# A change to a kernel

A Trainium2 kernel in raw Bass. Each change is traced through the code before it is run; then its result is given, and at the end why.

## The inputs

The reference program's inputs, by name, type and shape:

~~~text
x: float32 [16, 128, 256]
ctx_1024: float32 [16, 128, 256]
g_xattn: float32 [1]
g_ffn: float32 [1]
L0_xattn_ln_g: float32 [256]
L0_xattn_ln_b: float32 [256]
L0_xattn_cln_g: float32 [256]
L0_xattn_cln_b: float32 [256]
L0_xattn_Wq: float32 [256, 1024]
L0_xattn_Wkv: float32 [256, 128]
L0_xattn_Wo: float32 [1024, 256]
L0_xattn_Wff1: float32 [256, 2048]
L0_xattn_Wff2: float32 [1024, 256]
L0_ffn_gate_w: float32 [8, 256]
L0_ffn_up_w: float32 [8, 256, 256]
L0_ffn_up_b: float32 [8, 256]
L0_ffn_down_w: float32 [8, 256, 256]
L0_ffn_down_b: float32 [8, 256]
L0_ffn_sh_up_w: float32 [256, 256]
L0_ffn_sh_up_b: float32 [256]
L0_ffn_sh_down_w: float32 [256, 256]
L0_ffn_sh_down_b: float32 [256]
~~~

## The kernel

This version passes the check below. Parts that the changes do not touch are left out, as marked.

~~~python
from contextlib import ExitStack
import numpy as np
import concourse.bass as bass
from concourse import mybir
F32 = mybir.dt.float32
F32R = mybir.dt.float32r
I32 = mybir.dt.int32
ALU = mybir.AluOpType
ACT = mybir.ActivationFunctionType
AX = mybir.AxisListType
P = 128
NB, D = 16, 256
H, DH = 16, 64
FF = 1024
NE, HID = 8, 256
KT = D // P
NG = NB // 2
GT = 2 * P
NU = 8
NFF = FF // P
EPS = 1e-5
NEWTON = 3
LN_STEPS = 9 + 3 * NEWTON
# ... lines 24 to 38 left out
def ln_base(call):
    return call * LN_STEPS
# ... lines 41 to 50 left out
NPOS = NE + 1
STEPS = 4
ST = 4 * P
TPS = ST // P
NTS = NB - 2
NCH = 2 * NTS
TILES = NCH + NE - 1
WINDOW = 4
NWIN = (TILES + 1) // WINDOW
SHIFT = 3
assert (TILES - 3) % WINDOW == 0
TCOLS = TILES + TILES % 2
BACK_ORDER = [(3 * i + t, c) for i in range(3) for t, c in ((0, 0), (1, 0), (0, 1), (1, 1), (2, 0), (2, 1))]
BACK_ORDER += [(t, c) for ts in ((9, 10), (11, 12), (13,)) for c in range(2) for t in ts]
WAVE = NTS
USE_LT = 0
USE_DOWN = [1, 4, 6, 8]
USE_RANK = 3
USE_DENSE = 10
def program(nc, x, ctx_in, g_xattn, g_ffn, ln_g, ln_b, cln_g, cln_b, Wq, Wkv, Wo, Wff1, Wff2,
            gate_w, up_w, up_b, down_w, down_b, sh_up_w, sh_up_b, sh_down_w, sh_down_b, out):
    stack = ExitStack()
    with stack:
        def sb(name, shape, dt=F32):
            return stack.enter_context(nc.sbuf_tensor(name, shape, dt))
        def sem(name):
            return stack.enter_context(nc.semaphore(name))
        weights = sb("weights", [P, 20 * 1024], F32R)
        wq_t = weights[:, 0:4096].rearrange("p (a n) -> p a n", a=4)
# ... lines 80 to 82 left out
        wf1_t = weights[:, 4096:12288].rearrange("p (a k n) -> p a k n", a=2, k=KT)
        wf1 = [wf1_t[:, 0], wf1_t[:, 1]]
        wf2, wo = [[weights[:, at + 2048 * a:at + 2048 * (a + 1)].rearrange("p (k n) -> p k n", n=D) for a in range(2)]
                   for at in (12288, 16384)]
        gw = [sb("gw_h", [P, KT, P], F32R), sb("gw_l", [P, KT, P], F32R)]
# ... lines 88 to 90 left out
        all_rows = sb("all_rows", [32 + NE + 1, D])
# ... lines 92 to 95 left out
        xs = sb("xs", [P, NB, D])
        ct = sb("ct", [P, 2, D])
        xn = sb("xn", [P, 4, D])
# ... lines 99 to 103 left out
        oT = [acts[:, 4096 + D * i:4096 + D * (i + 1)].rearrange("p (k n) -> p k n", k=2) for i in (0, 1)]
        q_t = sb("q_t", [P, 2, H // 2, GT], F32R)
        q = [q_t[:, 0], q_t[:, 1]]
        kz = [sb("kz_h", [P, 2, 2, P], F32R), sb("kz_l", [P, 2, 2, P], F32R)]
        vv = [sb("vv_h", [P, 2, P], F32R), sb("vv_l", [P, 2, P], F32R)]
        pr = sb("pr", [P, 2, 4, P])
        nmax = sb("nmax", [P, 2, 4])
        den = sb("den", [P, 2, 4])
        rden = sb("rden", [P, 2, 4])
        th = sb("th", [P, GT])
        u1 = sb("u1", [P, GT])
        uf = sb("uf", [P, GT])
        bn = sb("bn", [P, 6, 6])
        mean = sb("mean", [P, 6])
        var = sb("var", [P, 6])
        rt = sb("rt", [P, 6])
        ry = sb("ry", [P, 6])
        xmT_t = sb("xmT_t", [P, 2 * KT, NB * P], F32R)
        xmT = [xmT_t[:, 0:KT], xmT_t[:, KT:2 * KT]]
        spare = sb("spare", [P, NB * P])
        lgT = spare[0:NE, :]
        rio = sb("rio", [P, NB, NE])
        bias = sb("bias", [P, KT, 1])
        g1 = sb("g1", [P, NB])
        g2 = sb("g2", [P, NB])
        g3 = sb("g3", [P, NB])
        lg, ga = [t.rearrange("p (t e) -> p t e", t=NB) for t in (th[:, 0:P], th[:, P:2 * P])]
        gb, oh1 = [t.rearrange("p (t e) -> p t e", t=NB) for t in (u1[:, 0:P], u1[:, P:2 * P])]
        comb = uf[:, 0:NPOS * NB].rearrange("p (c t) -> p c t", c=NPOS)
# ... lines 133 to 139 stand in the diff
        shared_brow, brow = acts[:, 0:D], acts[:, D:D + 2 * NE * D]
        ones, before = vv[0][:, 0, :], vv[0][:, 1, :]
        consts = tf.rearrange("p k n -> p (k n)")
        iota_lo, iota_tile = consts[:, 0:P], consts[:, P:P + 40]
        token = consts[:, 168:168 + NTS]
        slot_token = consts[:, 192:192 + TILES].bitcast(I32)
        token_slot = consts[:, 240:240 + NCH].bitcast(I32)
        window = consts[0:1, 272:272 + NWIN].bitcast(I32)
# ... lines 148 to 157 stand in the diff
        hsT = [wkk, wv]
        ys = stage[:, 0, :].rearrange("p (s n) -> p s n", s=4)
        last_lgT = all_rows[0:NE, :]
        hh = q_t.rearrange("p a m n -> p (a m n)").rearrange("p (s a m n) -> p s a m n", s=2, a=2, m=KT)
        hf = xn.rearrange("p a n -> p (a n)").rearrange("p (m n) -> p m n", m=KT)
        norm_rows = nc.dram_tensor("norm_rows", (NTS * P, D), F32).ap()
        slot_rows = nc.dram_tensor("slot_rows", (TILES * P, D), F32).ap()
        bias_rows = nc.dram_tensor("bias_rows", (2, 2 * NE + 1, D), F32).ap()
        bank = [stack.enter_context(nc.psum_tensor(f"bank{i}", [P, 512], F32)) for i in range(8)]
        sc_ps, t_ps, pv_ps, out_ps, mix_ps = bank[0:2], bank[2], bank[3], bank[4], bank[5:8]
        up_ps, dn_ps = bank[0:4], [*bank[5:8], bank[4]]
        rows_in = sem("rows_in")
        gates_loaded = sem("gates_loaded")
        dbrow_in = sem("dbrow_in")
        x_in = [sem(f"x_in{g}") for g in range(NG)]
        ctx_loaded = sem("ctx_loaded")
        stage_full = [sem(f"stage_full{i}") for i in range(NSTAGE)]
        kv_hi_done = sem("kv_hi_done")
        chunk_hi_done = sem("chunk_hi_done")
        chunk_split_done = [sem(f"chunk_split_done{n}") for n in range(NCA)]
        ring_hi_done = sem("ring_hi_done")
        ring_ready = sem("ring_ready")
        ident_done = sem("ident_done")
        rio_done = sem("rio_done")
        zeros_done = sem("zeros_done")
        cols_filled = sem("cols_filled")
        cols_done = sem("cols_done")
        gw_done = sem("gw_done")
# ... lines 186 to 191 left out
        x1norm_done = sem("x1norm_done")
# ... lines 193 to 207 left out
        oh_done = sem("oh_done")
        o_ready = sem("o_ready")
        wo_done = sem("wo_done")
        tanh_done = sem("tanh_done")
        u1_done = sem("u1_done")
        uh_done = sem("uh_done")
        u_ready = sem("u_ready")
        ff2_done = sem("ff2_done")
        x1_done = sem("x1_done")
        xmh_done = sem("xmh_done")
        link_done = sem("link_done")
        shifted_done = sem("shifted_done")
        gexp_done = sem("gexp_done")
        bias_done = sem("bias_done")
        comb_done = sem("comb_done")
        bias_split = sem("bias_split")
        bias_stored = sem("bias_stored")
        shared_zeroed = sem("shared_zeroed")
        shared_brow_in = sem("shared_brow_in")
        brow_zeroed = sem("brow_zeroed")
        brow_in = sem("brow_in")
        rows_stored = sem("rows_stored")
        sort_consts = sem("sort_consts")
# ... lines 231 to 236 stand in the diff
        gathered = [sem(f"gathered{i}") for i in range(4)]
        gT_filled = sem("gT_filled")
        xgh_done = sem("xgh_done")
        xg_ready = sem("xg_ready")
        tile_up_filled = sem("tile_up_filled")
        tile_silu_done = sem("tile_silu_done")
        hT_filled = sem("hT_filled")
        hTh_done = sem("hTh_done")
        hT_ready = sem("hT_ready")
        tile_down_filled = sem("tile_down_filled")
        y_copied = sem("y_copied")
        y_stored = [sem(f"y_stored{i}") for i in range(4)]
        back_in = [sem(f"back_in{i}") for i in range(3)]
        back_added = sem("back_added")
        up_filled = sem("up_filled")
        silu_done = sem("silu_done")
        hh_done = sem("hh_done")
        h_ready = sem("h_ready")
        dn_filled = sem("dn_filled")
        dn_freed = sem("dn_freed")
        written = sem("written")
        block = stack.enter_context(nc.Block())
        def buffer(n):
            if n < NCA:
                i = n % NSTAGE
                return (stage[:, i, :] if i < 2 else spare[:, (i - 2) * 1024:(i - 1) * 1024]), i
            i = (n - NCA) % 4
            return (stage[:, i, :] if i < 2 else pr.rearrange("p s h n -> p (s h n)") if i == 2
                    else spare[:, 1024:2048]), i
        def tile_loop(eng, step):
            for t in range(-2, WINDOW + 2):
                step(t, t % 4, None)
            with eng.Fori(1, (TILES - 3) // WINDOW - 1) as i:
                for j in range(WINDOW):
                    step(i * WINDOW + (2 + j), (2 + j) % 4, (i, j))
            for t in range(TILES - 1 - WINDOW, TILES + 2):
                step(t, t % 4, None)
        def runs(t):
            return not isinstance(t, int) or 0 <= t < TILES
        def back(n):
            if n < 24:
                return xmT_t[:, n // 6, (n % 6) * D:(n % 6 + 1) * D].bitcast(F32)
# ... lines 279 to 320 left out
        def _(sp):
# ... lines 322 to 324 left out
            def load_ctx(g):
                if g > 0:
                    sp.wait_ge(cnorm_done, g)
                sp.dma_start(ct[:, :, :], ctx_in[2 * g:2 * g + 2].rearrange("b p d -> p b d")
# ... lines 329 to 343 left out
            for g in range(2, NG):
# ... lines 345 to 353 left out
            for g in range(NG - 1):
                sp.wait_ge(x1norm_done, g + 1)
                sp.dma_start(norm_rows[g * GT:(g + 1) * GT].rearrange("(b p) d -> p b d", p=P), xn[:, 0:2, :]
                             ).then_inc(rows_stored, 16)
                if g + 3 < NG:
# ... lines 359 to 364 left out
            sp.wait_ge(pT_filled, NG * NU)
            load_chunk(NCA + 2)
            sp.wait_ge(dn_filled, USE_LT + 1)
            for c in range(3, NPOS):
                load_chunk(NCA + c)
            sp.wait_ge(brow_zeroed, 1)
            for a in range(2):
                sp.dma_start(brow[32 * a:32 * a + 1, :].bitcast(F32),
                             bias_rows[a, 0:2 * NE].rearrange("(o r) d -> o (r d)", o=1)).then_inc(brow_in, 16)
            for t in range(TILES):
# ... lines 375 to 384 left out
        def _(pool):
# ... lines 386 to 390 left out
            pool.dma_start(dbrow[1:NPOS, :], down_b).then_inc(dbrow_in, 16)
# ... lines 392 to 402 left out
            def expert_lo(c):
                src, dst = expert_split(c)
                pool.wait_ge(ring_hi_done, c + 1)
                for m in range(2):
                    done = pool.tensor_tensor(dst[:, 2 * m + 1], src[:, m], dst[:, 2 * m].bitcast(F32), ALU.subtract)
                done.then_inc(ring_ready, 1)
            def iteration(g, first=False, last=False):
                for s in range(NU):
                    u = g * NU + s
                    pool.wait_ge(rden_done, u + 1)
                    pool.tensor_tensor(pr[:, s % 2], pr[:, s % 2],
                                       rden[:, s % 2, :].unsqueeze(2).broadcast_to((P, 4, P)),
# ... lines 415 to 422 left out
                    if s == 6 and last:
                        expert_lo(0)
                    if first:
                        for n in CHUNK_SLOT.get(s, []):
                            split_lo(n)
                if not last:
                    transposed_lo(xnT, g * 2 + 4, xnT_ready)
            split_lo(2)
            split_lo(4)
            split_lo(5)
            iteration(0, first=True)
            with pool.Fori(1, NG - 1) as g:
                iteration(g)
            iteration(NG - 1, last=True)
            pool.wait_ge(xnT_ready, NG)
            pool.iota(iota_lo, [[1, P]], base=0, channel_multiplier=0, allow_small_or_imprecise_dtypes=True)
            pool.iota(iota_tile, [[1, 40]], base=0, channel_multiplier=0, allow_small_or_imprecise_dtypes=True)
            pool.iota(token, [[P, NTS]], base=0, channel_multiplier=1, allow_small_or_imprecise_dtypes=True
                      ).then_inc(sort_consts, 1)
            pool.wait_ge(pv_filled, NG * NU)
            pool.memset(ones.bitcast(F32), 1.0)
            pool.memset(before.bitcast(F32), 1.0).then_inc(sort_consts, 1)
            pool.wait_ge(sort_consts, 2)
            pool.affine_select(out=before, in_=before.bitcast(F32), compare_op=ALU.is_gt, fill=0.0,
                               base=0, pattern=[[1, P]], channel_multiplier=-1).then_inc(sort_consts, 1)
            for c in range(1, 5):
                expert_lo(c)
            pool.wait_ge(ff2_done, NG * NU)
            pool.wait_ge(wo_done, NG * NU)
            pool.memset(brow.bitcast(F32), 0.0).then_inc(brow_zeroed, 1)
            for c in range(5, NPOS):
                expert_lo(c)
            pool.wait_ge(rows_stored, 16 * (NG - 1))
            pool.wait_ge(sorted_done, 1)
            for t in range(TILES):
                if t >= 4:
                    pool.wait_ge(gT_filled, t - 3)
                pool.indirect_dma_start(rows_g[:, t % 4, :], None, norm_rows[:, :],
                                        bass.IndirectOffsetOnAxis(ap=slot_token[:, t:t + 1], axis=0)
                                        ).then_inc(gathered[t % 4], 16)
            pool.wait_ge(gT_filled, TILES)
            for i in range(4):
                pool.wait_ge(y_stored[i], 16 * len(range(i, TILES, 4)))
            for t in range(NTS):
                if t >= 3:
                    pool.wait_ge(back_in[t % 3], 32 * (t // 3))
                for c in range(2):
                    pool.indirect_dma_start(back(2 * t + c), None, slot_rows[:, :],
                                            bass.IndirectOffsetOnAxis(ap=token_slot[:, c * NTS + t:c * NTS + t + 1],
                                                                      axis=0)).then_inc(back_in[t % 3], 16)
        @block.scalar
        def _(act):
            for i, v in enumerate((ln_g, ln_b, cln_g, cln_b, sh_up_b)):
                act.dma_start(rows[i:i + 1, :], v.rearrange("(a n) -> a n", a=1)).then_inc(rows_in, 16)
            act.dma_start(rows[5:5 + NE, :], up_b).then_inc(rows_in, 16)
            act.dma_start(rows[5 + NE:NROW, :], gate_w).then_inc(rows_in, 16)
            for i, v in enumerate((g_xattn, g_ffn)):
                act.dma_start(gates_in[:, i:i + 1], v.rearrange("(a n) -> a n", a=1).broadcast_to((P, 1))
                              ).then_inc(gates_loaded, 16)
            def transposed_hi(name, g, first, last, dst):
                act.wait_ge(mix_freed, mix_index(name, g, first, last) + 1)
                act.activation(dst[:, :, :], tf[:, :, :], ACT.Copy).then_inc(tfh_done, 1)
            def keys_values_hi(g, first, last):
                b = mix_ps[mix_bank("K", g, first, last)]
                act.wait_ge(mix_filled, mix_index("K", g, first, last) + 1)
                for a in range(2):
                    r = slice(DH * a, DH * a + DH)
                    done = act.activation(kz[0][r, :, a, :], b[r, 0:GT].rearrange("p (b n) -> p b n", b=2),
                                          ACT.Copy, scale=DH ** -0.5)
# ... lines 492 to 496 left out
                act.activation(vv[0][:, :, :], halves(b, 2)[:, :, 0:P], ACT.Copy).then_inc(vh_done, 1)
            def queries_hi(pair, g, first, last):
                b = mix_ps[mix_bank(f"QP{pair}", g, first, last)]
                act.wait_ge(mix_filled, mix_index(f"QP{pair}", g, first, last) + 1)
                act.activation(q[0][:, 2 * pair:2 * pair + 2, :], halves(b, 2), ACT.Copy).then_inc(qh_done, 1)
            def attended_hi(u, very_first):
                act.wait_ge(pv_filled, u + 1)
                if not very_first:
                    act.wait_ge(wo_done, u)
                v = pv_ps[:, :].rearrange("p (m a n) -> p m a n", m=2, a=2)
                for a in range(2):
                    r = slice(DH * a, DH * a + DH)
                    done = act.activation(oT[0][r, :, :], v[r, :, a, :], ACT.Copy)
                done.then_inc(oh_done, 1)
            def probs_hi(u, very_first):
# ... lines 512 to 514 left out
                act.activation(pT[0][:, :], t_ps[:, :], ACT.Copy).then_inc(pTh_done, 1)
            def iteration(g, first=False, last=False):
                for s in range(NU + 2):
                    u = g * NU + s
                    if 1 <= s <= NU:
                        act.wait_ge(mix_freed, mix_index(f"FF{s - 1}", g, first, last) + 1)
                        if not (first and s < 3):
                            act.wait_ge(ff2_done, u - 2)
                        act.activation(uT[0][:, (s - 1) % 2, :], uf[:, :], ACT.Copy).then_inc(uh_done, 1)
# ... lines 524 to 550 left out
                    if s == 5 and not first:
                        act.wait_ge(mix_filled, mix_index("X1T", g, first, last) + 1)
                        act.activation(gates_in[:, 0:1], gates[:, 0:1], ACT.Copy)
                        x1_hi(g - 1, mix_ps[mix_bank("X1T", g, first, last)])
                    if s == 5 and last:
                        expert_hi(0)
# ... lines 557 to 563 left out
            def x1_hi(g, b):
                act.activation(xmT[0][:, :, bass.ds(g * GT, GT)], halves(b, KT), ACT.Copy).then_inc(xmh_done, 1)
            def expert_hi(c):
                src, dst = expert_split(c)
                landed(act, NCA + c)
                act.activation(dst[:, 0::2], src, ACT.Copy).then_inc(ring_hi_done, 1)
            def split_hi(n):
                src, hi, _ = chunk_split(n)
                landed(act, n)
                act.activation(hi, src, ACT.Copy).then_inc(chunk_hi_done, 1)
# ... lines 574 to 586 left out
            with act.Fori(1, NG - 1) as g:
                iteration(g)
            iteration(NG - 1, last=True)
            def up_bias(pos):
                act.activation(bias[:, :, :], cols[:, :, bass.ds(pos + 4, 1)], ACT.Copy).then_inc(bias_done, 1)
            def hidden_hi(step, parity, pos, n):
                act.wait_ge(bias_done, pos + 1)
                for m in range(KT):
                    act.wait_ge(up_filled, step * KT + (m + 1))
                    if not (isinstance(step, int) and step == 0):
                        act.wait_ge(h_ready, step * KT + (m - KT + 1))
                    act.activation(hf[:, m, 0:n], up_ps[2 * parity + m][:, 0:n], ACT.Silu,
                                   bias=bias[:, m, :]).then_inc(silu_done, 1)
                    act.wait_ge(silu_done, step * KT + (m + 1))
                    if m == 0:
                        if isinstance(step, int):
                            if step >= 2:
                                act.wait_ge(dn_filled, USE_DOWN[step - 2] + 2 if step < 6 else USE_DENSE + step - 5)
                        else:
                            act.wait_ge(dn_filled, step + (USE_DENSE - 5))
                    act.activation(hh[:, parity, 0, m, 0:n], hf[:, m, 0:n], ACT.Copy).then_inc(hh_done, 1)
            act.wait_ge(cols_done, 1)
            up_bias(0)
            expert_hi(1)
            expert_hi(2)
            act.wait_ge(shifted_done, 1)
            act.activation(ga[:, 0:NTS, :], gb[:, 0:NTS, :], ACT.Exp).then_inc(gexp_done, 1)
            act.wait_ge(rows_stored, 16 * (NG - 1))
            hidden_hi(0, 0, 0, ST)
            hidden_hi(1, 1, 0, ST)
            expert_hi(3)
            hidden_hi(2, 0, 0, ST)
            act.wait_ge(wo_done, NG * NU)
            for c in range(4, NPOS):
                expert_hi(c)
            act.wait_ge(last_filled, 1)
            act.wait_ge(bias_stored, 16 * 6)
            x1_hi(NG - 1, bank[2])
            def tile_step(t, c, loop):
                if runs(t):
                    act.wait_ge(tile_up_filled, t + 1)
                    if not (isinstance(t, int) and t < 2):
                        act.wait_ge(hT_filled, t - 1)
                    act.activation(hs[:, c % 2, :], bank[2 + c % 2][:, 0:HID], ACT.Silu).then_inc(tile_silu_done, 1)
                if runs(t + 2):
                    act.wait_ge(gT_filled, t + 3)
                    act.activation(xg[0][:, c % 2], halves(bank[c % 2], 4)[:, 0:2, :], ACT.Copy).then_inc(xgh_done, 1)
                if loop is None and t == TILES - 5:
                    act.wait_ge(shifted_done, 2)
                    act.activation(ga[:, NTS:NB, :], gb[:, NTS:NB, :], ACT.Exp).then_inc(gexp_done, 1)
                if runs(t - 1):
                    act.wait_ge(hT_filled, t)
                    if not (isinstance(t, int) and t < 3):
                        act.wait_ge(tile_down_filled, t - 2)
                    act.activation(hsT[0][(c + 1) % 2][:, :, :], halves(bank[4 + (c + 1) % 2], 4)[:, 0:2, :], ACT.Copy
                                   ).then_inc(hTh_done, 1)
            tile_loop(act, tile_step)
            hidden_hi(3, 1, 0, ST)
            up_bias(1)
            hidden_hi(STEPS, 0, 1, GT)
            up_bias(2)
# ... lines 648 to 653 left out
        def _(dve):
            def norm_step(call, k, lo, hi, g_ctx, g_x, g_x1, after):
# ... lines 656 to 661 left out
                if k < 3:
                    tiles = [None if g_ctx is None else [ct[:, i, :] for i in range(2)],
                             None if g_x is None else x_tiles(g_x), None if g_x1 is None else x_tiles(g_x1)][k]
# ... lines 665 to 676 left out
                elif k == 5:
                    done = dve.scalar_tensor_tensor(var[:, c], rt[:, c], D / 4.0, var[:, c], ALU.mult, ALU.add)
                elif k == 6:
                    dve.tensor_scalar(mean[:, c], mean[:, c], 0.5, None, ALU.mult)
                    for at, a, b in ((slice(0, 2), 1.0, EPS), (slice(2, 4), 1.0 + EPS, EPS * EPS), (slice(4, 6), 1.0, EPS)):
                        if lo <= at.start < hi:
                            done = dve.tensor_scalar(var[:, at], var[:, at], a / D, b, ALU.mult, ALU.add)
# ... lines 684 to 696 left out
            def norm_apply(call, tiles, dst, col, done):
                dve.wait_ge(ln_step, ln_base(call) + LN_STEPS)
                for i, t in enumerate(tiles):
                    last = dve.tensor_scalar(dst[:, i, :], t, mean[:, col + i:col + i + 1], ry[:, col + i:col + i + 1],
                                             ALU.subtract, ALU.mult)
                last.then_inc(done, 1)
            def x_tiles(g):
                return [xs[:, bass.ds(g * 2 + i, 1), :].rearrange("p a n -> p (a n)") for i in range(2)]
# ... lines 705 to 740 left out
            for t in kz + gw:
# ... lines 742 to 746 left out
            for k in range(LN_STEPS):
                norm_step(0, k, 0, 4, 0, 0, None, None)
            norm_apply(0, [ct[:, i, :] for i in range(2)], xn[:, 2:4, :], 0, cnorm_done)
            norm_apply(0, x_tiles(0), xn[:, 0:2, :], 2, xnorm_done)
            dve.wait_ge(cols_filled, 1)
            dve.tensor_copy(cols[:, :, :], bank[0][:, 0:KT * NROW].rearrange("p (k n) -> p k n", k=KT)
# ... lines 753 to 774 left out
            dve.tensor_copy(gw[0][:, :, 0:NE], gate_cols).then_inc(gw_done, 1)
            dve.wait_ge(gw_done, 1)
            dve.tensor_tensor(gw[1][:, :, 0:NE], gate_cols, gw[0][:, :, 0:NE].bitcast(F32), ALU.subtract
# ... lines 778 to 798 left out
            def iteration(g, first=False, last=False):
# ... lines 800 to 802 left out
                def small_step():
                    nonlocal at_step
                    if at_step < LN_STEPS:
# ... lines 806 to 808 left out
                for s in range(NU + 2):
# ... lines 810 to 827 left out
                    if s == 5:
                        if not first:
                            norm_apply(call, x_tiles(g - 1), xn[:, 0:2, :], 4, x1norm_done)
                        if not last:
                            norm_apply(call, [ct[:, i, :] for i in range(2)], xn[:, 2:4, :], 0, cnorm_done)
# ... lines 833 to 873 left out
                    if s == 6 and not last:
                        if not first:
                            dve.wait_ge(rows_stored, g * 16)
                        norm_apply(call, x_tiles(g + 1), xn[:, 0:2, :], 2, xnorm_done)
# ... lines 878 to 884 left out
            def residual(g):
                dve.wait_ge(wo_done, g * NU + NU)
# ... lines 887 to 891 left out
            for g in range(2, NG):
                dve.wait_ge(x_in[g], 16)
            with dve.Fori(1, NG - 1) as g:
                iteration(g)
            iteration(NG - 1, last=True)
            links = 0
            def link(ins):
                nonlocal links
                links += 1
                ins.then_inc(link_done, 1)
                dve.wait_ge(link_done, links)
            def hidden_lo(step, parity, n):
                for m in range(KT):
                    dve.wait_ge(hh_done, step * KT + (m + 1))
                    dve.tensor_tensor(hh[:, parity, 1, m, 0:n], hf[:, m, 0:n], hh[:, parity, 0, m, 0:n].bitcast(F32),
                                      ALU.subtract).then_inc(h_ready, 1)
            def add_tiles(use, bank_of, t0, pos):
                dve.wait_ge(dn_filled, use + 1)
                dve.wait_ge(dn_freed, use)
                for i in range(2):
                    t = t0 + i
                    done = dve.scalar_tensor_tensor(
                        xs[:, t, :], dn_ps[bank_of % 4][:, i * D:(i + 1) * D],
# ... lines 915 to 917 left out
            def add_shared(j):
                for half in range(2):
                    add_tiles(USE_DOWN[j] + half, USE_DOWN[j] + half, TPS * j + 2 * half, 0)
# ... lines 921 to 930 left out
            def per_tile(v, t0, t1):
                return v[:, t0:t1].unsqueeze(2).broadcast_to((P, t1 - t0, NE))
# ... lines 933 to 958 left out
            gate_logits(0, NTS, dn_ps[USE_LT], 1, (dn_filled, USE_LT + 1), (dn_freed, USE_LT + 1))
            gate_first(0, NTS, 1)
            hidden_lo(0, 0, ST)
            residual(NG - 1)
            gate_second(0, NTS)
            dve.memset(chosen[:, NTS * NE:].bitcast(F32), 0.0)
            dve.tensor_tensor(chosen[:, 0:NTS * NE].rearrange("p (t e) -> p t e", e=NE), oh1[:, 0:NTS, :],
                              lg[:, 0:NTS, :], ALU.add).then_inc(chosen_done, 1)
            hidden_lo(1, 1, ST)
            link(dve.memset(comb[:, 0, :], 1.0))
            link(dve.tensor_scalar(comb[:, 0, :], comb[:, 0, :], gates[:, 1:2], None, ALU.mult))
            def last_norm(steps):
                for k in steps:
                    norm_step(NG + 1, k, 4, 6, None, None, NG - 1, (x1norm_done, NG - 1))
            last_norm(range(0, 6))
            add_shared(0)
            dve.wait_ge(dn_filled, USE_RANK + 1)
            dve.wait_ge(sort_consts, 3)
            pos = dn_ps[USE_RANK % 4][:, 0:(NTS + 1) * NE].rearrange("p (t e) -> p t e", e=NE)
            a8, b8, c8 = small[:, 0:NE], small[:, NE:2 * NE], small[:, 2 * NE:3 * NE]
            link(dve.tensor_scalar(a8.bitcast(I32), pos[:, NTS, :], P - 1.0, None, ALU.add))
            link(dve.tensor_scalar(b8.bitcast(I32), a8.bitcast(I32), 7, None, ALU.logical_shift_right))
            link(dve.tensor_copy(c8, b8.bitcast(I32)))
            link(dve.tensor_copy(a8, c8))
            ends, other = a8, b8
            for d in (1, 2, 4):
                dve.tensor_copy(other[:, 0:d], ends[:, 0:d])
                link(dve.tensor_tensor(other[:, d:NE], ends[:, d:NE], ends[:, 0:NE - d], ALU.add))
                ends, other = other, ends
            link(dve.tensor_tensor(other, ends, c8, ALU.subtract))
            dve.scalar_tensor_tensor(rank[:, :, :], other.unsqueeze(1).broadcast_to((P, NTS, NE)), float(P),
                                     pos[:, 0:NTS, :], ALU.mult, ALU.add).then_inc(dn_freed, 1)
            dve.wait_ge(dn_freed, USE_RANK + 1)
            dve.tensor_tensor(slots8[:, 0:NTS, :], rank[:, :, :], oh1[:, 0:NTS, :], ALU.mult)
            link(dve.tensor_tensor(slots8[:, NTS:NCH, :], rank[:, :, :], lg[:, 0:NTS, :], ALU.mult))
            fslot, ilo, ihi, flo, fhi = [small[:, 32 + 32 * i:32 + 32 * i + NCH] for i in range(5)]
            link(dve.tensor_reduce(fslot, slots8, AX.X, ALU.add))
            link(dve.tensor_copy(token_slot, fslot))
            dve.tensor_scalar(ilo.bitcast(I32), token_slot, P - 1, None, ALU.bitwise_and)
            link(dve.tensor_scalar(ihi.bitcast(I32), token_slot, 7, None, ALU.logical_shift_right))
            dve.tensor_copy(flo, ilo.bitcast(I32))
            link(dve.tensor_copy(fhi, ihi.bitcast(I32)))
            def hots(w):
                eq = is_tile.rearrange("p (n c) -> p n c", n=WAVE)
                link(dve.tensor_tensor(eq, fhi[:, w * WAVE:(w + 1) * WAVE].unsqueeze(2).broadcast_to((P, WAVE, TCOLS)),
                                       iota_tile[:, 0:TCOLS].unsqueeze(1).broadcast_to((P, WAVE, TCOLS)), ALU.is_equal))
# ... lines 1005 to 1015 stand in the diff
            link(dve.tensor_scalar(tile_expert, tile_expert, NE - 1.0, None, ALU.min))
            by_window = tile_expert.rearrange("p (w k) -> p w k", k=WINDOW)
            link(dve.tensor_copy(pack, by_window[:, 0:NWIN, 0]))
# ... lines 1019 to 1030 stand in the diff
                    add_shared(2)
                if t == 0:
                    dve.wait_ge(last_filled, 2)
                    dve.tensor_copy(last_lgT, bank[3][0:NE, 0:GT]).then_inc(last_read, 1)
                if t == 2:
                    gate_logits(NTS, NB, bank[7][:, D:], 2, (last_filled, 3), (last_read, 3))
                if t == TILES - 5:
                    gate_first(NTS, NB, 2)
                if t == TILES - 4:
                    gate_second(NTS, NB)
                if t == TILES - 3:
                    gate_weights(0, NB)
                if t == TILES - 2:
                    dve.tensor_tensor(oh1[:, NTS:NB, :], oh1[:, NTS:NB, :], per_tile(g1, NTS, NB), ALU.mult)
                    link(dve.tensor_tensor(lg[:, NTS:NB, :], lg[:, NTS:NB, :], per_tile(g2, NTS, NB), ALU.mult))
                    link(dve.tensor_tensor(comb[:, 1:NPOS, NTS:NB].rearrange("p e t -> p t e"), oh1[:, NTS:NB, :],
                                           lg[:, NTS:NB, :], ALU.add))
            def tile_step(t, c, loop):
                if runs(t + 2):
                    dve.wait_ge(xgh_done, t + 3)
                    dve.tensor_tensor(xg[1][:, c % 2], halves(bank[c % 2], 4)[:, 0:2, :], xg[0][:, c % 2].bitcast(F32),
                                      ALU.subtract).then_inc(xg_ready, 1)
                if runs(t - 1):
                    dve.wait_ge(hTh_done, t)
                    dve.tensor_tensor(hsT[1][(c + 1) % 2][:, :, :], halves(bank[4 + (c + 1) % 2], 4)[:, 0:2, :],
                                      hsT[0][(c + 1) % 2][:, :, :].bitcast(F32), ALU.subtract).then_inc(hT_ready, 1)
                if runs(t - 2):
# ... lines 1058 to 1065 left out
                    dve.tensor_copy(ys[:, b, :], bank[6 + c % 2][:, 0:D]).then_inc(y_copied, 1)
# ... lines 1067 to 1069 left out
            hidden_lo(3, 1, ST)
            hidden_lo(STEPS, 0, GT)
            add_shared(3)
            def add_back(t, c, i=None):
# ... lines 1074 to 1078 left out
                else:
                    dve.wait_ge(back_in[t], i * 32 + 32)
                    at = xs[:, bass.ds(i * 3 + t, 1), :].rearrange("p a n -> p (a n)")
                    src = xmT_t[:, bass.ds(i, 1), (2 * t + c) * D:(2 * t + c + 1) * D].rearrange("p a n -> p (a n)")
# ... lines 1083 to 1087 left out
            hidden_lo(STEPS + 1, 1, GT)
            add_dense(0, 0)
            with dve.Fori(0, NE // 2 - 1) as i:
                for j in range(2):
                    hidden_lo(i * 2 + (STEPS + 2 + j), j, GT)
# ... lines 1093 to 1104 left out
        def _(pe):
# ... lines 1106 to 1114 left out
            def transposes(b, tiles):
                for i in range(2):
                    for k in range(KT):
                        done = pe.transpose(b[:, k * GT + i * P:k * GT + (i + 1) * P], tiles[:, i, k * P:(k + 1) * P],
                                            ident[:, :])
                return done
            def norm_T(name, g, first, last, gn):
# ... lines 1122 to 1124 left out
                transposes(b, xn[:, 0:2] if isx else xn[:, 2:4]).then_inc(mix_filled, 1)
# ... lines 1126 to 1131 left out
            def values(g, first, last, gn):
                b = mix("V", g, first, last)
                for i in range(2):
                    for k in range(KT):
                        done = matmul3(b[:, i * GT:(i + 1) * GT], [t[:, k, i * P:(i + 1) * P] for t in cnT],
                                       [w[:, k, :].unsqueeze(1).broadcast_to((P, 2, P)) for w in wv],
# ... lines 1138 to 1148 left out
            def logits(b, g):
                for k in range(KT):
                    done = matmul3(b[:, 0:GT], [w[:, k, :] for w in gw],
                                   [t[:, k, bass.ds(g * GT, GT)] for t in xmT], k == 0, k == KT - 1)
                return done
# ... lines 1154 to 1159 left out
            def project(u, s, last_of_group):
                pe.wait_ge(o_ready, u + 1)
                b = s % 2
                for m in range(2):
                    done = matmul3(out_ps[:, b * D:(b + 1) * D], [t[:, m, :] for t in oT],
                                   [w[:, 2 * (s // 2) + m, :] for w in wo], False, last_of_group)
                done.then_inc(wo_done, 1)
            def iteration(g, first=False, last=False):
# ... lines 1168 to 1170 left out
                for s in range(NU + 2):
# ... lines 1172 to 1189 left out
                    if s == 7 and not first:
# ... lines 1191 to 1193 left out
                        logits(b, g - 1).then_inc(mix_filled, 1)
# ... lines 1195 to 1224 left out
                    if 1 <= s <= NU:
# ... lines 1226 to 1229 left out
                        for b in range(2):
                            done = matmul3(out_ps[:, b * D:(b + 1) * D],
                                           [t[:, (s - 1) % 2, b * P:(b + 1) * P] for t in uT],
                                           [w[:, s - 1, :] for w in wf2], s == 1 and b == 0, False)
                        done.then_inc(ff2_done, 1)
# ... lines 1235 to 1237 left out
                    if s == 5 and not first:
                        b = mix("X1T", g, first, last)
                        pe.wait_ge(x1norm_done, g)
                        transposes(b, xn[:, 0:2]).then_inc(mix_filled, 1)
# ... lines 1242 to 1249 left out
            for k in range(KT):
                done = pe.transpose(bank[0][:, k * NROW:(k + 1) * NROW], rows[:, k * P:(k + 1) * P],
# ... lines 1252 to 1264 left out
            with pe.Fori(1, NG - 1) as g:
                iteration(g)
            iteration(NG - 1, last=True)
# ... lines 1268 to 1274 left out
            def add_bias(b, row):
                pe.matmul(b, ones, shared_brow if row is None else brow[:, bass.ds(row, D)], start=True, stop=False,
# ... lines 1277 to 1285 left out
            def down(step, parity, w, bias_row, b, pair):
                for i in range(2):
                    t = 2 * pair + i
                    add_bias(b[:, i * D:(i + 1) * D], bias_row)
                    for k in range(KT):
                        done = matmul3(b[:, i * D:(i + 1) * D], [hh[:, parity, a, k, t * P:(t + 1) * P] for a in range(2)],
                                       [w(2 + a, k, 0, D) for a in range(2)], False, k == KT - 1)
                done.then_inc(dn_filled, 1)
# ... lines 1294 to 1300 left out
            def shared_up(j):
                up(j, j % 2, shared_w, j * ST, ST)
            def shared_down(j):
                pe.wait_ge(h_ready, KT * j + KT)
                for pair in range(2):
                    down(j, j % 2, shared_w, None, down_bank(USE_DOWN[j] + pair), pair)
            def dense_up(e, parity):
                up(e + STEPS, parity, expert_w(e), NTS * P, GT)
            def dense_down(e, parity):
                pe.wait_ge(h_ready, e * KT + (STEPS * KT + KT))
                down(e + STEPS, parity, expert_w(e), e * D + NE * D, down_bank(e + USE_DENSE, parity), 0)
            pe.wait_ge(mix_freed, len(MIX_PRO) + len(MIX_FIRST) + (NG - 2) * len(MIX_MID) + len(MIX_LAST))
# ... lines 1313 to 1315 left out
            done.then_inc(dn_filled, 1)
            split(pe, NCA)
            pe.wait_ge(exp_done, NG * NU)
            shared_up(0)
            project(NG * NU - 1, NU - 1, True)
            pe.wait_ge(pT_ready, NG * NU)
            shared_up(1)
            pe.wait_ge(shared_brow_in, 32)
            pe.wait_ge(sort_consts, 3)
            shared_down(0)
            b = down_bank(USE_RANK)
            pe.wait_ge(x1_done, NG)
            n = (NTS + 1) * NE
            pe.wait_ge(sort_consts, 3)
            pe.wait_ge(chosen_done, 1)
            pe.matmul(b[:, 0:n], before, chosen, start=True, stop=False, skip_group_check=True)
            for d in range(1, NTS + 1):
                done = pe.matmul(b[:, d * NE:n], ones, chosen[:, 0:n - d * NE], start=False, stop=d == NTS,
                                 skip_group_check=True)
            done.then_inc(dn_filled, 1)
            shared_up(2)
            shared_down(1)
            def slot_tokens(b, w):
                pe.wait_ge(hot_done, w + 1)
                for n in range(WAVE):
                    done = pe.matmul(b[:, 0:TCOLS], lo_hot[w][:, n, :], hi_hot[w][:, n, :], start=w + n == 0,
                                     stop=w == 1 and n == WAVE - 1, skip_group_check=True)
# ... lines 1343 to 1359 stand in the diff
                k = loop[1] if loop else t - 2 if t < 2 else (t - 2) % WINDOW
                if t == -1 if loop is None and t < WINDOW else k == 0:
                    w = loop[0] if loop else max(t - 2, 0) // WINDOW
                    experts_of = pe.value_load(window[0:1, bass.ds(w, 1)])
                if runs(t):
                    e = pe.snap((experts_of >> (SHIFT * (k + 2))) & (NE - 1))
                    b = bank[2 + c % 2][:, 0:HID]
                    pe.wait_ge(xg_ready, t + 1)
                    if loop is None and t in (0, 1):
                        pe.wait_ge(last_read, t + 1)
                    add_bias(b, e * D)
                    for kt in range(KT):
                        done = matmul3(b, [x[:, c % 2, kt, :] for x in xg], [expert_w(e)(a, kt, 0, HID) for a in range(2)],
                                       False, kt == KT - 1)
                    done.then_inc(tile_up_filled, 1)
                if runs(t + 2):
                    g = (c + 2) % 4
                    pe.wait_ge(gathered[g], loop[0] * 16 + 32 if loop else 16 * ((t + 2) // 4 + 1))
                    b = bank[c % 2]
                    for kt in range(KT):
                        done = pe.transpose(b[:, kt * P:(kt + 1) * P], rows_g[:, g, kt * P:(kt + 1) * P], ident[:, :])
                    done.then_inc(gT_filled, 1)
                if runs(t - 1):
                    pe.wait_ge(tile_silu_done, t)
                    if loop is None and t == 1:
                        pe.wait_ge(dn_freed, USE_DOWN[2] + 2)
                    b = bank[4 + (c + 1) % 2]
# ... lines 1387 to 1389 left out
                if loop is None and t == 2:
                    for i in range(2):
                        done = pe.transpose(bank[7][:, D + i * NE:D + (i + 1) * NE], last_lgT[:, i * P:(i + 1) * P],
                                            ident[0:NE, 0:NE])
                    done.then_inc(last_filled, 1)
                if runs(t - 2):
                    e = pe.snap((experts_of >> (SHIFT * k)) & (NE - 1))
                    b = bank[6 + c % 2][:, 0:D]
                    pe.wait_ge(hT_ready, t - 1)
                    if loop is None and t == 3:
                        pe.wait_ge(last_read, 3)
                    if not (isinstance(t, int) and t < 4):
                        pe.wait_ge(y_copied, t - 3)
                    add_bias(b, e * D + NE * D)
                    for kt in range(KT):
                        done = matmul3(b, [x[c % 2][:, kt, :] for x in hsT],
                                       [expert_w(e)(2 + a, kt, 0, D) for a in range(2)], False, kt == KT - 1)
# ... lines 1407 to 1410 left out
            pe.wait_ge(y_copied, TILES)
            shared_down(3)
# ... lines 1413 to 1422 left out
def kernel(**inputs):
# ... lines 1424 to 1431 left out
    args.append(nc.dram_tensor("out_x", (NB, P, D), F32, kind="ExternalOutput").ap())
# ... lines 1433 to 1435 left out
~~~

## The check

Each version is built for the chip and then run in the instruction-level simulator with its race detector on. The run must end, and the outputs must be finite and agree with the reference within bounds. A version can fail by a data race, a semaphore race, a deadlock, NaN or inf, wrong values, a read of memory that it has not written, or a refusal by the build. The simulator fills memory that was never written with NaN and refuses most reads of bytes that still belong to an earlier tile.

## Change 1, to the kernel above

~~~diff
--- before.py
+++ after.py
@@ -133,7 +133,7 @@
         shared = weights[:, 0:2048].rearrange("p (m k n) -> p m k n", m=4, k=KT)
         experts = weights[:, 4096:]
         lo_hot = [t.rearrange("p (n c) -> p n c", n=WAVE)
-                  for t in (weights[:, 2048:2048 + WAVE * P], q_t.rearrange("p a m n -> p (a m n)")[:, 0:WAVE * P])]
+                  for t in (weights[:, 2048:2048 + WAVE * P], q_t.rearrange("p a m n -> p (a m n)")[:, 2048:2048 + WAVE * P])]
         chosen = weights[:, 4096 - (NTS + 1) * NE:4096]
         hi_hot = [t.rearrange("p a b n -> p (a b n)")[:, 0:WAVE * TCOLS].rearrange("p (n c) -> p n c", n=WAVE)
                   for t in kz]
@@ -148,10 +148,11 @@
         rank = spare[:, 0:NTS * NE].rearrange("p (t e) -> p t e", e=NE)
         slots8 = spare[:, 128:128 + NCH * NE].rearrange("p (t e) -> p t e", e=NE)
         small = spare[:, 384:576]
-        tile_cmp = spare[0:1, 576:576 + 40 * NE].rearrange("p (t e) -> p t e", e=NE)
-        tile_expert = spare[0:1, 900:940]
-        is_tile = ct.rearrange("p a n -> p (a n)")[:, 0:WAVE * TCOLS]
-        pack = spare[0:1, 940:940 + NWIN]
+        flat_ct = ct.rearrange("p a n -> p (a n)")
+        tile_cmp = flat_ct[0:1, 0:40 * NE].rearrange("p (t e) -> p t e", e=NE)
+        tile_expert = flat_ct[0:1, 320:360]
+        pack = flat_ct[0:1, 360:360 + NWIN]
+        is_tile = flat_ct[:, 0:WAVE * TCOLS]
         rows_g = spare[:, 0:4 * D].rearrange("p (s n) -> p s n", s=4)
         xg = kz
         hs = ct
@@ -231,6 +232,7 @@
         chosen_done = sem("chosen_done")
         hot_done = sem("hot_done")
         wave_used = sem("wave_used")
+        windows_done = sem("windows_done")
         sorted_done = sem("sorted_done")
         last_filled = sem("last_filled")
         last_read = sem("last_read")
@@ -1005,11 +1007,17 @@
                 dve.tensor_tensor(hi_hot[w], eq, token.unsqueeze(2).broadcast_to((P, WAVE, TCOLS)), ALU.mult)
                 dve.tensor_tensor(lo_hot[w], flo[:, w * WAVE:(w + 1) * WAVE].unsqueeze(2).broadcast_to((P, WAVE, P)),
                                   iota_lo.unsqueeze(1).broadcast_to((P, WAVE, P)), ALU.is_equal).then_inc(hot_done, 1)
-            hidden_lo(2, 0, ST)
             hots(0)
-            dve.wait_ge(dn_filled, USE_DOWN[2] + 2)
+            dve.wait_ge(dn_filled, USE_DOWN[1] + 2)
             dve.wait_ge(hot_done, 1)
             hots(1)
+            hidden_lo(2, 0, ST)
+            add_shared(1)
+            dve.wait_ge(wave_used, 2)
+            dve.tensor_copy(slot_token, bank[3][:, 0:TILES]).then_inc(sorted_done, 1)
+            last_norm(range(6, LN_STEPS))
+            norm_apply(NG + 1, x_tiles(NG - 1), xn[:, 0:2, :], 4, x1norm_done)
+            dve.wait_ge(hot_done, 2)
             link(dve.tensor_tensor(tile_cmp, iota_tile[0:1, :].unsqueeze(2).broadcast_to((1, 40, NE)),
                                    ends[0:1, :].unsqueeze(1).broadcast_to((1, 40, NE)), ALU.is_ge))
             link(dve.tensor_reduce(tile_expert, tile_cmp, AX.X, ALU.add))
@@ -1019,12 +1027,7 @@
             for k in range(1, WINDOW + 2):
                 link(dve.scalar_tensor_tensor(pack, by_window[:, k // WINDOW:k // WINDOW + NWIN, k % WINDOW],
                                               float(1 << (SHIFT * k)), pack, ALU.mult, ALU.add))
-            link(dve.tensor_copy(window, pack))
-            dve.wait_ge(wave_used, 2)
-            dve.tensor_copy(slot_token, bank[3][:, 0:TILES]).then_inc(sorted_done, 1)
-            last_norm(range(6, LN_STEPS))
-            norm_apply(NG + 1, x_tiles(NG - 1), xn[:, 0:2, :], 4, x1norm_done)
-            add_shared(1)
+            dve.tensor_copy(window, pack).then_inc(windows_done, 1)
             x1_lo(NG - 1, bank[2]).then_inc(last_read, 1)
             def last_group(t):
                 if t == -1:
@@ -1343,17 +1346,18 @@
                 return done
             ids = bank[3]
             pe.wait_ge(silu_done, 2 * KT)
-            shared_down(2)
             slot_tokens(ids, 0).then_inc(wave_used, 1)
             slot_tokens(ids, 1).then_inc(wave_used, 1)
+            shared_down(2)
+            pe.wait_ge(x1norm_done, NG)
+            transposes(bank[2], xn[:, 0:2]).then_inc(last_filled, 1)
+            pe.wait_ge(sorted_done, 1)
+            pe.wait_ge(last_read, 1)
+            logits(bank[3], NG - 1).then_inc(last_filled, 1)
             for n in range(NE):
                 split(pe, NCA + 1 + n)
             pe.wait_ge(brow_in, 32)
-            pe.wait_ge(sorted_done, 1)
-            pe.wait_ge(x1norm_done, NG)
-            transposes(bank[2], xn[:, 0:2]).then_inc(last_filled, 1)
-            pe.wait_ge(last_read, 1)
-            logits(bank[3], NG - 1).then_inc(last_filled, 1)
+            pe.wait_ge(windows_done, 1)
             experts_of = None
             def tile_step(t, c, loop):
                 nonlocal experts_of
~~~

### Trace

1. Diff, in order.
- `lo_hot[1]` moves from `q_t` columns 0:1792 to 2048:3840 (WAVE = 14, 14*128 = 1792).
- `tile_cmp`, `tile_expert` and `pack` move from `spare` 576:949 to `flat_ct` 0:320, 320:360 and 360:369. `is_tile` stays at `flat_ct` 0:504 (TCOLS = 36).
- A new semaphore, `windows_done`, is added.
- DVE: `hidden_lo(2, 0, ST)` moves behind `hots(1)`. The wait before `hots(1)` drops from `USE_DOWN[2] + 2` = 8 to `USE_DOWN[1] + 2` = 6. `add_shared(1)`, the `slot_token` copy with `sorted_done`, and the last norm move ahead of the tile_cmp/pack chain. A `hot_done` 2 wait is added. The `window` copy now increments `windows_done`.
- PE: `shared_down(2)` goes behind both `slot_tokens`. The bank 2 transposes and the bank 3 logits go ahead of the `split` waits. The `sorted_done` wait now precedes only the logits, and a `windows_done` wait precedes the tile loop.

2. `lo_hot[1]` against `hh`. `hh` views `q_t` (4096 columns) with s = 2, so parity 0 is 0:2048 and parity 1 is 2048:4096. The new place lies inside parity 1, last read by `shared_down(1)`, uses 4 and 5. The new wait of 6 on `dn_filled` covers both (LT 1, shared 0 up to 3, rank 4, shared 1 up to 6). DVE's own parity 1 write in `hidden_lo(1)` is read by those same matmuls. The next parity 1 writer is `hidden_hi(3, 1, 0, ST)`, after ACT's tile loop. That loop waits on `gT_filled`, incremented by PE after `slot_tokens(ids, 1)`, and PE matmuls complete in program order. This overlay is safe.

3. Can the new order deadlock around `hidden_lo(2)`? DVE waits for `dn_filled` 6, so PE must finish `shared_down(1)`. That needs `h_ready` 4, from `hidden_lo(0)` and `hidden_lo(1)`, both issued earlier. PE then waits for `hot_done` 1 and 2, which DVE issues without needing `shared_down(2)`. `shared_down(2)` needs `h_ready` 6 from `hidden_lo(2)`, which follows `hots(1)`. The body of `down_bank` is left out; `add_shared(0)` and the rank step have brought `dn_freed` to 4 by then. No cycle shows.

4. `hf` against the last norm. `hf` is a view of all of `xn`, so `norm_apply(NG + 1, ..., xn[:, 0:2, :], ...)` overwrites `hf[:, 0]`. `hidden_lo(2)` reads it, after `hh_done` 5 and 6, and stands before the norm on DVE. ACT's read of `hf` is covered by the same `hh_done` waits. The order is right.

5. Bank 3 and bank 2. `ids` is bank 3, read last by the Silu of step 1; `pe.wait_ge(silu_done, 2 * KT)` covers it. DVE reads bank 3 after `wave_used` 2, and the logits overwrite it only after `sorted_done` 1. The transposes into bank 2 come after the same Silu wait and `x1norm_done` NG. `last_read` 1 comes from `x1_lo`, which stands after the window chain; that chain needs only DVE work and `hot_done` 2, so the chain does not block PE for ever. The body of `split` is left out.

6. The `flat_ct` overlays. `tile_cmp` at 0:320 overwrites the `eq` of `hots(1)`; `dve.wait_ge(hot_done, 2)` stands before it, on the increment of the instruction after the one reading `eq`. Each write of `tile_expert` and `pack` precedes its reads through `link`. `hs` is also `ct`: ACT writes it after `tile_up_filled` 1, which PE raises after `windows_done` 1. The pack reads end before that increment, so these three names are ordered.

7. `window` itself. PE's `value_load` once relied on `sorted_done`, which followed `link(dve.tensor_copy(window, pack))`. Now `sorted_done` precedes it, and `pe.wait_ge(windows_done, 1)` takes over. PE is closed by that line.

8. Who else waits on `sorted_done`? Pool does: `pool.wait_ge(rows_stored, 16 * (NG - 1))`, `pool.wait_ge(sorted_done, 1)`, then `pool.indirect_dma_start(rows_g[:, t % 4, :], ...)`. `rows_g` is `spare[:, 0:4 * D]`, columns 0:1024. For t = 0..3 there is no `gT_filled` wait, so slots 0:256, 256:512, 512:768 and 768:1024 are filled as soon as `sorted_done` is 1.
   What sort scratch in `spare` is still live then? `rank` and `slots8` are read only before `fslot`. `flo` and `fhi` are read in `hots`, before `wave_used` 2. `tile_cmp`, `tile_expert` and `pack` have left `spare`. The remaining operand of the moved chain is `ends`.

9. Where is `ends`? `small = spare[:, 384:576]`, so a8 is 384:392, b8 is 392:400 and c8 is 400:408. The loop `for d in (1, 2, 4)` swaps three times from `ends, other = a8, b8`: b8, then a8, then b8. The final `ends` is b8, `spare` columns 392:400. `link(dve.tensor_tensor(other, ends, c8, ...))` does not rebind it. Gather t = 1 writes `rows_g[:, 1]`, columns 256:512 on all partitions, and so covers `ends[0:1, :]`.

10. Is the read ordered before that gather? DVE's order is now: `slot_token` copy with `sorted_done`, 12 minus 6 or more norm steps (LN_STEPS = 18, so 12 remain), `norm_apply`, the `hot_done` wait, and then `tensor_tensor(tile_cmp, ..., ends[0:1, :]..., ALU.is_ge)`. The read follows the increment that releases Pool. Could another Pool wait come later than the read?
   - `rows_stored` at 112 needs only seven stores, whose last wait is `x1norm_done` 7, from the group iterations; the final norm is the eighth.
   - The `expert_lo` waits are on `ring_hi_done`, from ACT's `expert_hi`, issued before ACT's `last_filled` wait.
   - Pool's printed waits include neither `windows_done` nor `last_read`.

   Nothing printed holds the gather back until DVE has read `ends`. Before the change the read preceded `sorted_done` on DVE, with linked completions between, so that increment ordered it.

11. Consequence. The DMA writes on its own engines while DVE still owes a read of the same bytes. The norm makes the window long, so on many schedules normalized rows would replace the cumulative ends, giving a wrong expert per tile. The unordered pair exists whichever lands first, and the race detector meets it before any output is compared.

12. Remaining places. `add_shared(1)` waits `dn_filled` 5 and 6 and `dn_freed` 4 and 5, all reachable. Gathers for t >= 4 wait on `gT_filled`, raised by PE after `windows_done`, so only t = 1 among the first four matters for `ends`.

13. Weighing: the overlays in `q_t` and `ct` and the PE reorder hold. The `ends` read at `spare` 392:400 against gather t = 1 is unordered on every schedule, since `sorted_done` was raised too early for that operand. A data race is forecast as the first failure, with wrong values as its possible later effect.

Verdict before the run: it fails with a data race (chance of passing: 4 in 100).

### Result

The version failed with a data race.

~~~text
RaceCondition: Single-core race (core 0)
READ(spare) without proper synchronization with prior op WRITE(spare) that updates gathered1 to 16, but this READ only waited on gathered1 >= 0. The prior op is SDMA packets on SWDGE queue 0 (qPoolDynamic) engines 0,1,2,3,4,5,6,7,8,9,10,11,12,13,14,15 (#3 on engine 0).
Prior Instruction I-450 :  PL DMACopy out=[dt.float32@spare_set+256:[[2048, 128], [1, 256]]] in=[dt.float32@norm_rows_set:[[256, 1792], [1, 256]], dt.int32@tf_set+193:[[512, 128], [1, 1]], R[Pool_last_index_448]] queue=qPoolDynamic mode=Copy oob_is_err=True cce_op=AluOpType.bypass single_packet=False ant_dge_precooked=False  update:S[gathered1]+=16
Current Instruction I-2626 : DVE TensorTensor wait:S[hot_done]>=2 out=[dt.float32@ct_set:[[512, 1], [1, 320]]] in=[dt.float32@tf_set+128:[[512, 1], [1, 40], [0, 8]], dt.float32@spare_set+392:[[2048, 1], [0, 40], [1, 8]]] op=AluOpType.is_ge  update:S[link_done]++1
~~~

## Trying a fix

Steps 8 to 10 found this fault. The prior op, I-450, is Pool's gather t = 1 into `spare` 256:512; the current one, DVE's I-2626, reads `ends` at 392 with `hot_done` but no `gathered1` wait. The operand has to leave `spare` before `sorted_done`; `ct` has eight columns free.

~~~diff
--- before.py
+++ after.py
@@ -1012,4 +1012,6 @@
             dve.wait_ge(hot_done, 1)
             hots(1)
+            ends_row = flat_ct[0:1, WAVE * TCOLS:WAVE * TCOLS + NE]
+            link(dve.tensor_copy(ends_row, ends[0:1, :]))
             hidden_lo(2, 0, ST)
             add_shared(1)
@@ -1020,5 +1022,5 @@
             dve.wait_ge(hot_done, 2)
             link(dve.tensor_tensor(tile_cmp, iota_tile[0:1, :].unsqueeze(2).broadcast_to((1, 40, NE)),
-                                   ends[0:1, :].unsqueeze(1).broadcast_to((1, 40, NE)), ALU.is_ge))
+                                   ends_row.unsqueeze(1).broadcast_to((1, 40, NE)), ALU.is_ge))
             link(dve.tensor_reduce(tile_expert, tile_cmp, AX.X, ALU.add))
             link(dve.tensor_scalar(tile_expert, tile_expert, NE - 1.0, None, ALU.min))
~~~

The linked copy finishes before `sorted_done`, so the early gathers meet no later read of `ends`. The copy fills `flat_ct` 504:512, exactly behind `is_tile` (14 * 36 = 504) and clear of `tile_cmp`, `tile_expert` and `pack`; ACT writes `hs` there only behind `windows_done`. One more link is counted by the helper itself. The remaining risk is a second fault in the reordered PE and DVE work, some of which rests on left-out bodies. Chance of passing: 86 in 100.

The patched version passed the check.

The pass confirms that the early gathers no longer meet a read of `ends`, and that `flat_ct` 504:512 is free for the copy; the patched version was not run on a chip. The patch cures the fault. It adds one linked copy ahead of `hidden_lo(2, 0, ST)` and gives up eight columns of `ct`, but no part of the change. The printed lines show no other operand to move. The try says that the operand has to leave `spare`. That is one way: a Pool wait on `windows_done` before the gathers would also put them behind the read, but would hold them back until the window chain is done (not run).

## Why change 1 failed

The deciding rule is that a buffer's next writer, when another engine issues it, must be ordered behind the buffer's last read by some wait. Among the printed Pool waits, only the one on `sorted_done` could do that for this read, so its increment had to follow the read. Before the change the `tile_cmp` read stood ahead of `sorted_done` on DVE, with linked completions between. A chip is exposed to the same race: the Trainium skill's architecture page calls unsynchronised access to the same memory a real hazard. Gathered rows in place of the ends would likely pick wrong experts (not run).

The trace in hindsight. The forecast was right, by the real cause. Steps 8 to 10 decided it.

One count is false. Step 10 says "12 minus 6 or more norm steps"; LN_STEPS is 18 and `range(6, LN_STEPS)` gives 12, as its own parenthesis says.

Recounted and standing: `dn_filled` 6, `dn_freed` 4, `h_ready` 4 and 6, `rows_stored` 112.

Steps 3 and 5 left `down_bank` and `split` open as left-out lines. The failure does not test them. The patched version keeps the change's order on PE and ended without a deadlock or a race, so neither body breaks that order. No second fault was named.

To carry over. When a semaphore increment moves ahead of other work on its engine, list everything its waiters overwrite and check the inputs as well as the outputs of the work left behind, here `ends` under `rows_g`.
